# A change to a kernel

A Trainium2 kernel in raw Bass. Each change is traced through the code before it is run; then its result is given, and at the end why.

## The inputs

From the reference program:

~~~python
kernel_name = 'mk_prb_d2_jaxref_r8_c8ced8'
~~~

The reference program's inputs, by name, type and shape:

~~~text
L0_attn_x: float32 [2, 512, 256]
L0_attn_Wq: float32 [256, 128]
L0_attn_Wk: float32 [256, 128]
L0_attn_Wkg1: float32 [256, 16]
L0_attn_Wkg2: float32 [16, 128]
L0_attn_bkg2: float32 [128]
L0_attn_Wv: float32 [256, 256]
L0_attn_Wg: float32 [256, 256]
L0_attn_bg: float32 [256]
L0_attn_Wo: float32 [256, 256]
L0_attn_ln1_w: float32 [256]
L0_attn_ln2_w: float32 [256]
L0_attn_W1: float32 [256, 704]
L0_attn_W3: float32 [256, 704]
L0_attn_W2: float32 [704, 256]
L0_ffn_w_gate_up: float32 [2048, 256]
L0_ffn_w_proj: float32 [256, 1024]
L1_attn_w_qkv: float32 [256, 768]
L1_attn_b_qkv: float32 [768]
L1_attn_w_out: float32 [256, 256]
L1_attn_b_out: float32 [256]
L1_ffn_Wq: float32 [256, 256]
L1_ffn_Wk: float32 [256, 256]
L1_ffn_Wv: float32 [256, 256]
L1_ffn_Wo: float32 [256, 256]
L1_ffn_w_ln1: float32 [256]
L1_ffn_w_ln2: float32 [256]
L1_ffn_Wr: float32 [8, 256]
L1_ffn_Wg: float32 [8, 512, 256]
L1_ffn_Wu: float32 [8, 512, 256]
L1_ffn_Wd: float32 [8, 256, 512]
~~~

## The kernel

This version passes the check below. Parts that the changes do not touch are left out, as marked.

~~~python
import math
import numpy as np
import concourse.bass as bass
from concourse import mybir
from concourse.alu_op_type import AluOpType as ALU
F32 = mybir.dt.float32
F32R = mybir.dt.float32r
BF16 = mybir.dt.bfloat16
I32 = mybir.dt.int32
U32 = mybir.dt.uint32
ACT = mybir.ActivationFunctionType
AX = mybir.AxisListType
P = 128
D = 256
KC = D // P
CH = 512
NC = 2
TPC = CH // P
NT = NC * TPC
H = 16
HD = D // H
KD = 8
# ... lines 23 to 25 left out
SWH = sum(SW)
# ... lines 27 to 49 left out
CONST = [("ident", P), ("sel", 8 * P), ("selt", 15 * H), ("rope", TPC * 8), ("iota", 8), ("one", 2), ("mask", P)]
# ... lines 51 to 53 left out
    def tick(self, key):
        self.n += 1
        known = self.order.setdefault(key, self.n)
        assert known == self.n, (key, known, self.n)
        return self.sem, 1
    def upto(self, key):
        return self.sem, self.order.get(key, 1)
def build(nc, orders, w_pack, t_pack, c_pack, vec_pack, bias_pack, x_in, out):
    from contextlib import ExitStack
    ctx = ExitStack()
    with ctx:
# ... lines 65 to 82 left out
        ident = sb("ident", [P], F32)
# ... lines 84 to 86 left out
        maskf = sb("maskf", [P], F32)
        identb = sb("identb", [P], BF16)
        maskb = sb("maskb", [P], BF16)
        vec = sb("vec", [16], F32)
        bias = sb("bias", [1280], F32)
        X = sb("X", [NT, D], F32)
        XN = sb("XN", [NT, D], F32)
        XA = sb("XA", [NT, D], F32)
        XTh = sb("XTh", [KC, NC * CH], F32R)
        XTl = sb("XTl", [KC, NC * CH], F32R)
        x1_at = cursor[0]
        X1h = sb("X1h", [KC, NC * CH], F32R)
        X1l = sb("X1l", [KC, NC * CH], F32R)
# ... lines 100 to 103 left out
        hm = sb("hm", [3, CH], F32)
# ... lines 105 to 124 left out
        m1, _ = plan([("w1h", [2, SWH], F32R), ("w1l", [2, SWH], F32R), ("w3h", [2, SWH], F32R),
# ... lines 126 to 128 left out
        m3, _ = plan([("w2h", [6, D], F32R), ("w2l", [6, D], F32R)], qka_at)
# ... lines 130 to 140 left out
        L0 = {**r0, **m0, **m1, **m2, **m3, **m4, **m5, **m6}
# ... lines 142 to 146 left out
        qkv_w, _ = plan([("qkv0h", [2 * 768], F32R), ("qkv0l", [2 * 768], F32R), ("qkv1h", [2 * 768], F32R),
# ... lines 148 to 151 left out
        l1a, _ = plan([("P3", [2, 3, 4, CH], BF16)], o)
        l1c, o2 = plan([("qkt", [3, CH], F32), ("rr", [2, CH], F32), ("rt", [2, 32, 4], F32)], mlp_at)
        wo_w, _ = plan([("wo0h", [512], F32R), ("wo0l", [512], F32R), ("wo1h", [512], F32R), ("wo1l", [512], F32R),
                        ("wrh", [256], F32R), ("wrl", [256], F32R)], x1_at)
        pta, _ = plan([("PTa", [4, 1280], F32)], mlp_at)
        ew = []
        for s in range(2):
            q, _ = plan([(f"{w}{s}_{x}", [1024], F32R) for w in ("eg", "eu", "ed") for x in "hl"], slot_at[s])
            ew.append(q)
        L1 = {**l1, **l1a, **l1b, **l1c, **pta}
        CONSTS = 16 * (len(CONST) + 2)
        Wh, Wl = {}, {}
# ... lines 164 to 174 left out
        def flat(t):
            a = t[:]
            return a if len(a.shape) == 2 else a.rearrange("p a b -> p (a b)")
        def wv(t, n):
            return flat(t).rearrange("p (k n) -> p k n", n=n)
        banks = [ctx.enter_context(nc.psum_tensor(f"bank{i}", [P, CH], F32)) for i in range(8)]
        pieces = nc.dram_tensor("pieces", [4, 3, 512, CH], BF16).ap()
        s_const = sem("constants_loaded")
        s_x = [sem("x0_loaded"), sem("x1_loaded")]
        s_stg = [sem(f"stage{i}_loaded") for i in range(NSTG)]
# ... lines 185 to 192 left out
        mm = tally("products_done")
# ... lines 194 to 196 left out
        lo = tally("low_parts")
        proj = tally("projection_copied")
        dproj = tally("projection_taken")
        decay = tally("decay_ready")
        sgl = tally("silu_g_ready")
# ... lines 202 to 238 left out
        setup = tally("constants_cast")
# ... lines 240 to 250 left out
            return [s for s in range(len(steps)) if steps[s][0] == u]
        FF = [s for c in range(NC) for s in steps_of(("ff", c))]
        SWS = [s for c in range(NC) for s in steps_of(("sw", c))]
        MOE = [s for u in units if u[0] not in ("ff", "sw") for s in steps_of(u)]
        LAG = 2
# ... lines 256 to 267 stand in the diff
            if 0 <= i - 2 < N_GLA:
                ORDER.append(("read", i - 2))
            if last_in is not None:
                ORDER.append(("hm", last_in))
                last_in = None
            if i < N_GLA:
                ORDER.append(("rep", i))
            if i in ff_slot:
                last_in = ff_slot[i]
                ORDER.append(("in", last_in))
            if 0 <= i - 3 < N_GLA:
                ORDER.append(("red", i - 3))
            if i in ff_slot and last_in >= LAG:
                ORDER.append(("out", last_in - LAG))
                if (last_in - LAG) % FF_STEPS == FF_STEPS - 1:
                    ORDER.append(("ss", (last_in - LAG) // FF_STEPS))
# ... lines 284 to 292 stand in the diff
                [("wo", 1, 0), ("wo", 1, 1)], [("rms", 1, 0)], [("xat", 1, 0), ("xat", 1, 1)],
                [("swout", 0)], [("ln", 0, 0)], [("ln", 0, 1)], [("l1", 0, "xt", 0), ("l1", 0, "xt", 1)],
                [("l1", 0, "x1", 0), ("l1", 0, "x1", 1)]]
        for i, s in enumerate(SWS):
            ORDER += [("in", s), ("hm", s)]
            if i >= LAG:
                ORDER.append(("out", s - LAG))
# ... lines 300 to 323 left out
        after = {}
# ... lines 325 to 386 left out
        def stack(sp, n, h0=0, h1=H):
            for j in range(6):
                for dst, row, part in ((stacks[n % 2][0], 0, PIECE_Q[j]), (stacks[n % 2][1], 256, PIECE_K[j])):
                    src = pieces[n, part, row + HD * h0:row + HD * h1, :].rearrange("(h r) t -> r h t", r=HD)
                    sp.dma_start(dst[HD * j:HD * (j + 1), h0:h1, :], src).then_inc(s_stack[n % 2][h0 // 8], 16)
        @block.sync
        def _(sp):
            sp.dma_start(X[:, 0:TPC, :], x_in[0].rearrange("(t p) d -> p t d", p=P)).then_inc(s_x[0], 16)
            o = 0
            for (name, n), t in zip(CONST, (ident, L0["wf"], L0["selt"], rope, iota8, one, maskf)):
                src = c_pack[:, o:o + n]
                dst = flat(t)[:, 0:n]
                sp.dma_start(dst, src).then_inc(s_const, 16)
                o += n
            sp.dma_start(vec[:], vec_pack).then_inc(s_const, 16)
            sp.dma_start(bias[:], bias_pack).then_inc(s_const, 16)
            sp.dma_start(X[:, TPC:NT, :], x_in[1].rearrange("(t p) d -> p t d", p=P)).then_inc(s_x[1], 16)
            def load(j):
                if j >= NSTG:
                    sp.wait_ge(*w_split.upto(j - NSTG))
                _n, _c, m, src = JOBS[j]
                sp.dma_start(stg[:, j % NSTG, 0:m], w_pack[:, src:src + m]).then_inc(s_stg[j % NSTG], 16)
# ... lines 409 to 411 left out
            sp.wait_ge(*setup.upto("sel"))
            for i, p in enumerate(PIECES):
                if i >= 2:
                    sp.wait_ge(*t_abs.upto((PIECES[i - 2], 0)))
                sp.dma_start(L0["wf"][:, i % 2, :], t_pack[:, p * CH:(p + 1) * CH]).then_inc(s_wf[i % 2], 16)
            for j in range(n0, LAST_JOB["qkv1"] + 1):
                load(j)
            for n in range(4):
                sp.wait_ge(*p_l.upto(4 * n + 3))
                for pc in range(3):
                    sp.dma_start(pieces[n, pc].rearrange("(b r) t -> r b t", r=P), L1["P3"][:, n % 2, pc]).then_inc(s_pw, 16)
                if n == 0:
                    sp.wait_ge(s_pw, 48)
                    stack(sp, 0)
            sp.wait_ge(s_pw, 4 * 48)
            sp.wait_ge(*mm.upto(("v", N_TILES // 2 - 1)))
# ... lines 428 to 430 left out
            for n in (2, 3):
                for half in range(2):
                    sp.wait_ge(*mm.upto(("st", H * (n - 2) + 8 * half + 7, 2)))
# ... lines 434 to 436 left out
            for c in range(NC):
                for t in range(TPC):
                    sp.wait_ge(*ydone.upto(((("moe", NE - 1), c), t)))
                sp.dma_start(out[c].rearrange("(t p) d -> p t d", p=P), X[:, c * TPC:(c + 1) * TPC, :]).then_inc(s_out, 16)
            sp.wait_ge(s_out, 32)
        @block.tensor
        def _(pe):
            held = {}
            def claim(b, who, key):
                if b in held:
                    pe.wait_ge(*held[b][0].upto(held[b][1]))
                held[b] = (who, key)
# ... lines 449 to 452 left out
            def product(outap, terms, start=True, stop=True, **kw):
                n = len(terms)
                for i, (a, b_) in enumerate(terms):
                    last = nc.tensor.matmul(outap, a, b_, start=start and i == 0, stop=stop and i == n - 1, **kw)
                return last
            def feature(b, w, n, col, M, xh, xl, c):
                h_, l_ = wv(Wh[w], n), wv(Wl[w], n)
                cs = slice(c * CH, (c + 1) * CH)
                terms = []
                for k in range(KC):
                    terms += [(h_[:, k, col:col + M], xh[:, k, cs]), (h_[:, k, col:col + M], xl[:, k, cs]),
                              (l_[:, k, col:col + M], xh[:, k, cs])]
                return product(banks[b][0:M, :], terms)
            def token(outap, w, n, col, N, xh, xl, t, **kw):
                h_, l_ = wv(Wh[w], n), wv(Wl[w], n)
                ts = slice(t * P, (t + 1) * P)
                terms = []
                for k in range(KC):
                    terms += [(xh[:, k, ts], h_[:, k, col:col + N]), (xh[:, k, ts], l_[:, k, col:col + N]),
                              (xl[:, k, ts], h_[:, k, col:col + N])]
                return product(outap, terms, **kw)
# ... lines 474 to 489 stand in the diff
                        ("kg1", P, 0, lo, ("kg", 0, c)), ("q", P, 0, proj, ("q", c)), ("k", P, 0, dproj, ("k", c)),
                        ("v", D, 0, lo, ("v", 0, c, 0)), ("v", D, P, lo, ("v", 0, c, 1))]):
# ... lines 492 to 510 stand in the diff
                    last = nc.tensor.transpose(bb[:, q * P:(q + 1) * P], L0["wq"][:, PIECES.index(p) % 2, q * P:(q + 1) * P],
                                               identb[:])
                last.then_inc(*mm.tick(("tern", p)))
            def mlp_in(s, gb, ub):
                (kind, c), m, n = steps[s]
                for b, gate, who in ((gb, True, sgr), (ub, False, hmr)):
                    claim(b, who, s)
                    key = ("gate" if gate else "up", s)
                    cs = slice(c * CH, (c + 1) * CH)
                    if kind == "ff":
# ... lines 521 to 523 left out
                        terms = [(L0["wgu"][:, k, col:col + P], x[:, k, cs]) for k in range(KC) for x in (XTh, XTl)]
                        product(banks[b][:], terms).then_inc(*mm.tick(key))
                    elif kind == "sw":
                        feature(b, "w1" if gate else "w3", SWH, SWO[m], SW[m], X1h, X1l, c).then_inc(*mm.tick(key))
                    else:
                        feature(b, f"{'eg' if gate else 'eu'}{kind[1]}", EI, m * P, P, XTh, XTl, c).then_inc(*mm.tick(key))
            def mlp_out(s, yb):
# ... lines 531 to 537 left out
                M = SW[m] if kind == "sw" else P
# ... lines 539 to 572 left out
            def replicate(i):
                c, d = i // H, i % H
                if d == 0:
                    for h2 in range(2):
                        pe.wait_ge(*lo.upto(("v", 0, c, h2)))
                claim(d % 2, ug, i)
                cs = slice(c * CH, (c + 1) * CH)
                product(banks[d % 2][:], [(L0["sel"][:, d % 8, :], L0["VTh"][:, d // 8, cs]),
                                          (L0["sel"][:, d % 8, :], L0["VTl"][:, d // 8, cs])]).then_inc(*mm.tick(("rep", i)))
# ... lines 582 to 598 left out
            def qk_project(u):
# ... lines 600 to 602 left out
                if u % TPC == 0:
                    for k in range(KC):
                        pe.wait_ge(*lo.upto((("xt", "x1")[a], 1, c, k)))
# ... lines 606 to 662 left out
            def attend(q, j):
                n = q // 4
                c, a = n // 2, n % 2
                if j == 0:
# ... lines 667 to 672 left out
                    claim(6, o_sb, q)
# ... lines 674 to 678 left out
                                            pt[:, hh, PT_AT[j]:PT_AT[j] + w], start=j == 0, stop=j == 3,
                                            skip_group_check=True)
                if j == 3:
                    last.then_inc(*pv.tick(q))
            def attend_rows(q):
# ... lines 684 to 693 stand in the diff
                elif op == "tern2":
                    to_products(it[1])
                elif op == "in":
                    if it[1] in SWS and steps[it[1]][1] == 0:
                        c = steps[it[1]][0][1]
                        for k in range(KC):
                            pe.wait_ge(*lo.upto(("xat", 0, c, k)))
                        for w in ("w1", "w3"):
                            wait_w(w)
                    if it[1] in MOE and steps[it[1]][1] == 0:
                        (_, e), c = steps[it[1]][0]
                        for k in range(KC):
                            pe.wait_ge(*lo.upto(("mt", 1, c, k)))
# ... lines 707 to 721 left out
                elif op == "wo":
                    _, c, pr = it
                    wait_w("o")
                    for k in range(KC):
                        pe.wait_ge(*lo.upto(("got", 0, c, k)))
# ... lines 727 to 731 left out
                elif op == "l1":
                    _, c, v, k = it
# ... lines 734 to 753 left out
                elif op == "at":
                    _, n, k = it
                    pe.wait_ge(*tok.upto(("att", 4 * n + 3)))
                    claim(7, lo, ("at", n, k))
                    transposes(7, lambda t: XA[:, n // 2 * TPC + t, k * P:(k + 1) * P]).then_inc(*mm.tick(("at", n, k)))
                elif op == "wout":
                    _, n, pr = it
                    c, a = n // 2, n % 2
                    for k in range(KC):
                        pe.wait_ge(*lo.upto(("at", n, k)))
# ... lines 764 to 768 left out
                elif op == "mt":
                    _, c, k = it
# ... lines 771 to 773 left out
                elif op == "lg":
                    c = it[1]
                    for k in range(KC):
                        pe.wait_ge(*lo.upto(("mt", 1, c, k)))
                    wait_w("wr")
                    claim(7, proj, ("lg", c))
                    feature(7, "wr", P, 0, P, XTh, XTl, c).then_inc(*mm.tick(("lg", c)))
                elif op == "lgt":
                    c = it[1]
                    pe.wait_ge(*proj.upto(("lg", c)))
                    claim(7, dproj, ("lgt", c))
                    transposes(7, lambda t: L1["lgT"][:, t * P:(t + 1) * P]).then_inc(*mm.tick(("lgt", c)))
        @block.scalar
        def _(act):
            def link(ins):
                ins.then_inc(*act_chain.tick(act_chain.n))
                act.wait_ge(*act_chain.upto(act_chain.n - 1))
            def high(dst, b, key, scale=None, M=P):
                act.wait_ge(*mm.upto(key))
                src = banks[b][0:M, :]
                if scale is None:
                    ins = nc.scalar.copy(dst, src)
                else:
# ... lines 797 to 809 stand in the diff
                high(L0["KGh"][:], 0, ("kg", 0, c))
                act.wait_ge(*mm.upto(("q", c)))
# ... lines 812 to 829 stand in the diff
                if i < 8:
                    dst = L0["wgu"][:, :, 2 * i * P:(2 * i + 2) * P].rearrange("p k (r n) -> p r k n", n=P)
                    src = src.rearrange("p (r k n) -> p r k n", r=2, k=2)
                else:
# ... lines 834 to 837 left out
            def absolute(p):
                i = PIECES.index(p)
                act.wait_ge(s_wf[i % 2], 16 * (i // 2 + 1))
                if i >= 1:
                    act.wait_ge(*t_done.upto(PIECES[i - 1]))
                link(nc.scalar.copy(L0["wb"][:], L0["wf"][:, i % 2, :]))
                nc.scalar.activation(L0["ab"][:], L0["wb"][:], ACT.Abs).then_inc(*t_abs.tick((p, 0)))
                if i >= 2:
                    act.wait_ge(*t_sgn.upto(PIECES[i - 2]))
                nc.scalar.activation(L0["sgn"][:, i % 2, :], L0["wb"][:], ACT.Sign).then_inc(*t_abs.tick((p, 1)))
                act.wait_ge(*t_abs.upto((p, 1)))
            def mlp_gate(s, gb):
                (kind, c), m, n = steps[s]
                M = SW[m] if kind == "sw" else P
# ... lines 852 to 854 left out
                nc.scalar.activation(sg[0:M, s % 2, :], banks[gb][0:M, :], ACT.Silu).then_inc(*sgr.tick(s))
            def mlp_high(s):
                (kind, c), m, n = steps[s]
                M = SW[m] if kind == "sw" else P
# ... lines 859 to 861 left out
                nc.scalar.copy(ah[0:M, s % 3, :], hm[0:M, s % 3, :]).then_inc(*ahr.tick(s))
                if kind == "ff":
                    if s >= 1:
                        act.wait_ge(*(accr if s - 1 < FF_STEPS else accr2).upto(s - 1))
                    nc.scalar.activation(L0["sq"][:, 0, :], hm[:, s % 3, :], ACT.Square).then_inc(*sqr.tick(s))
# ... lines 867 to 875 left out
            def qk_scaled(u):
# ... lines 877 to 881 left out
                nc.scalar.copy(L1["qkt"][:, u % 3, D:2 * D], banks[u % 2][:, D:2 * D]).then_inc(*qk_act.tick(("qkt", u)))
            def exps(g):
# ... lines 884 to 889 left out
                        act.wait_ge(s_pw, 4 * 48)
                pt = L1["PTa" if q % 2 == 0 else "PTb"]
                for i_, (b, lo_, w) in enumerate(((3, 0, 512), (4, 512, 512), (5, 1024, 256))):
                    act.wait_ge(*mm.upto(("st", g, i_)))
# ... lines 894 to 900 stand in the diff
                elif op == "in":
                    mlp_gate(it[1], mlp_banks(it[1])[0])
                elif op == "hm":
                    mlp_high(it[1])
                elif op == "ot":
                    _, c, half = it
                    act.wait_ge(*red.upto(c * H + 8 * half + 7))
# ... lines 908 to 910 left out
                elif op == "gn" and it[2] == 0:
                    act.wait_ge(*tok.upto(("cen", it[1])))
                    nc.scalar.activation(flat(L0["otok"]), flat(L0["cen"]), ACT.Square).then_inc(*g_sq.tick(it[1]))
                elif op in ("got", "xat"):
                    _, c, k = it
                    high(X1h[:, k, c * CH:(c + 1) * CH], spare(c, k), (op, 0, c, k),
                         scale=None if op == "got" else vec[:, 2 + k:3 + k])
                elif op == "l1":
                    _, c, v, k = it
                    cs = slice(c * CH, (c + 1) * CH)
# ... lines 921 to 950 left out
                elif op == "at":
                    _, n, k = it
                    high(XTh[:, k, n // 2 * CH:(n // 2 + 1) * CH], 7, ("at", n, k))
                elif op == "mt":
                    _, c, k = it
                    high(XTh[:, k, c * CH:(c + 1) * CH], 7, ("mt", 1, c, k), scale=vec[:, 6 + k:7 + k])
                elif op == "lg":
                    act.wait_ge(*mm.upto(("lg", it[1])))
                    nc.scalar.copy(L1["lgT"][:], banks[7][:]).then_inc(*proj.tick(("lg", it[1])))
                elif op == "lgt":
                    act.wait_ge(*dproj.upto(("gap", it[1])))
                    nc.scalar.activation(small[:, 11, 0:TPC], small[:, 10, 0:TPC], ACT.Exp).then_inc(*gate_e.tick(it[1]))
        @block.vector
        def _(dve):
# ... lines 965 to 968 left out
            def link(ins):
                tell(ins)
                told()
# ... lines 972 to 986 left out
            def norm_stats(layer, c):
                stats(X, c)
                v, r1, vv, r2 = (small[:, i, 0:TPC] for i in range(4))
                link(nc.vector.tensor_scalar(v, mv[:, :, 1], EPS, None, ALU.add))
                rsqrt(r1, v, TPC, 4)
                link(nc.vector.tensor_tensor(vv, r1, r1, ALU.mult))
                link(nc.vector.tensor_tensor(vv, vv, mv[:, :, 1], ALU.mult))
                link(nc.vector.tensor_scalar(vv, vv, EPS, None, ALU.add))
                rsqrt(r2, vv, TPC, 4)
                link(nc.vector.tensor_tensor(r2, r2, r1, ALU.mult))
            def norm_rows(layer, c):
                r1, r2 = small[:, 1, 0:TPC], small[:, 3, 0:TPC]
                for t in range(TPC):
                    g = c * TPC + t
                    nc.vector.tensor_scalar(XN[:, g, :], X[:, g, :], mv[:, t, 0:1], r1[:, t:t + 1], ALU.subtract,
                                            ALU.mult).then_inc(*dve_chain.tick(dve_chain.n))
                    nc.vector.tensor_scalar(XA[:, g, :], X[:, g, :], mv[:, t, 0:1], r2[:, t:t + 1], ALU.subtract,
                                            ALU.mult).then_inc(*xn_ready.tick((layer, c, t)))
                dve.wait_ge(*xn_ready.upto((layer, c, TPC - 1)))
            def low(dst, b, hi_t, key, scale=None):
                dve.wait_ge(*hi.upto(key))
                if scale is None:
                    ins = nc.vector.tensor_tensor(dst, banks[b][:], hi_t.bitcast(F32), ALU.subtract)
# ... lines 1010 to 1054 stand in the diff
                scl, half, thr = small[:, 5, 0:G // 2].bitcast(BF16), small[:, 7, 0:G // 2].bitcast(BF16), small[:, 6, 0:G]
                g3 = lambda t: t[:].rearrange("p (g n) -> p g n", n=64)
                spread = lambda t: t.unsqueeze(2).broadcast_to([P, G, 64])
                dve.wait_ge(*t_abs.upto((p, 0)))
                link(nc.vector.tensor_reduce(thr, g3(L0["ab"]), AX.X, ALU.add))
                link(nc.vector.tensor_scalar(scl, thr, 1.0 / 64, 1e-8, ALU.mult, ALU.max))
                link(nc.vector.tensor_scalar(half, scl, 0.5, None, ALU.mult))
                link(nc.vector.tensor_tensor(g3(L0["ms"]), g3(L0["ab"]), spread(half), ALU.is_gt))
                link(nc.vector.tensor_tensor(g3(L0["ms"]), g3(L0["ms"]), spread(scl), ALU.mult))
                link(nc.vector.tensor_tensor(L0["dl"][:], L0["ms"][:], L0["ab"][:], ALU.subtract))
                if i >= 1:
                    dve.wait_ge(*t_sgn.upto(PIECES[i - 1]))
                nc.vector.tensor_tensor(L0["rs"][:], L0["ab"][:], L0["dl"][:], ALU.add).then_inc(*t_done.tick(p))
                dve.wait_ge(*t_done.upto(p))
            def mlp(s, ub):
                (kind, c), m, n = steps[s]
# ... lines 1071 to 1076 stand in the diff
                        dve.wait_ge(*sqr.upto(s - 3))
                nc.vector.tensor_tensor(hm[0:M, s % 3, :], sg[0:M, s % 2, :], banks[ub][0:M, :], ALU.mult).then_inc(*hmr.tick(s))
            def sum_squares(s):
                if s not in FF or steps[s][0][1] == 0 or s in squares_summed:
                    return
                squares_summed.add(s)
# ... lines 1083 to 1086 left out
                else:
                    dve.wait_ge(*accr2.upto(s - 1))
                    ins = nc.vector.tensor_tensor(L0["acc"][:, c, :], L0["acc"][:, c, :], L0["sq"][:, 0, :], ALU.add)
                ins.then_inc(*accr2.tick(s))
            squares_summed = set()
            def ff_out(c):
# ... lines 1093 to 1095 left out
                nc.vector.tensor_scalar(v, banks[4][:, 0:TPC], 1.0 / 1024, EPS_F32, ALU.mult, ALU.add).then_inc(*dproj.tick(("ss", c)))
                dve.wait_ge(*dproj.upto(("ss", c)))
                rsqrt(r, v, TPC, 4)
                for t in range(TPC):
                    g = c * TPC + t
                    nc.vector.scalar_tensor_tensor(X[:, g, :], banks[6 + t // 2][:, t % 2 * D:(t % 2 + 1) * D], r[:, t:t + 1],
                                                   X[:, g, :], ALU.mult, ALU.add).then_inc(*ydone.tick((u, t)))
# ... lines 1103 to 1110 stand in the diff
                    .then_inc(*ug.tick(i))
            def gla_scan(i):
                c = i // H
                dve.wait_ge(*ug.upto(i))
                if i >= 2:
                    dve.wait_ge(*qs.upto(i - 2))
                nc.vector.tensor_tensor_scan(L0["S"][:, i % 2, :], L0["AT"][:, c * CH:(c + 1) * CH], L0["U"][:, i % 3, :], 0.0,
                                             ALU.mult, ALU.add).then_inc(*sc.tick(i))
            def rows_in(c, pr):
                dve.wait_ge(*mm.upto(("otok", c, pr)))
                nc.vector.tensor_copy(L0["otok"][:, 2 * pr:2 * pr + 2, :].rearrange("p t d -> p (t d)"),
                                      banks[spare(c, pr)][:]).then_inc(*dproj.tick(("otok", c, pr)))
            def group_norm(c, stage):
# ... lines 1124 to 1127 left out
                if stage == 0:
                    for pr in range(2):
                        dve.wait_ge(*dproj.upto(("otok", c, pr)))
# ... lines 1131 to 1143 left out
                else:
                    link(nc.vector.tensor_tensor(nat(L0["cen"]), nat(L0["cen"]), wide(rs_), ALU.mult))
                    for pr in range(2):
                        dve.wait_ge(*sgl.upto((c, pr)))
                    nc.vector.tensor_tensor(L0["cen"][:], L0["cen"][:], XA[:, c * TPC:(c + 1) * TPC, :], ALU.mult)\
                        .then_inc(*tok.tick(("got", c)))
            def rms_rows(c, dst, key):
# ... lines 1151 to 1155 left out
                for t in range(TPC):
                    tell(nc.vector.tensor_scalar(dst[:, t, :], XA[:, c * TPC + t, :], r[:, t:t + 1], None, ALU.mult)) \
                        if t < TPC - 1 else \
                        nc.vector.tensor_scalar(dst[:, t, :], XA[:, c * TPC + t, :], r[:, t:t + 1], None, ALU.mult)\
                        .then_inc(*tok.tick((key, c)))
            def sw_out(c):
                u = ("sw", c)
                for pr in range(2):
                    dve.wait_ge(*y.upto(steps_of(u)[-1]))
                    t0 = c * TPC + 2 * pr
                    link(nc.vector.tensor_tensor(XA[:, t0:t0 + 2, :], banks[6 + pr][:].rearrange("p (t d) -> p t d", t=2),
                                                 XA[:, t0:t0 + 2, :], ALU.add))
                    for i in range(2):
# ... lines 1169 to 1175 stand in the diff
                if u >= 2:
                    dve.wait_ge(*p_l.upto(u - 2))
                nc.vector.tensor_tensor(b4(L1["rr"][:, u % 2, :]), b4(banks[4 + u % 2][:]), part3(u, 0), ALU.subtract)\
                    .then_inc(*p_r.tick(u))
            def v_rows(u):
                n, pr = u // TPC, u // 2
                a, t0 = n % 2, n // 2 * TPC + u % TPC - 1
                dve.wait_ge(*mm.upto(("v", pr)))
                dst = L1[f"Va{a}"][:, t0:t0 + 2, :, 0:HD]
                src = banks[6 + pr % 2][:].rearrange("p (t h d) -> p t h d", t=2, h=H)
                if a == 0:
                    for i in range(2):
                        ins = nc.vector.tensor_tensor(dst[:, i], src[:, i],
# ... lines 1189 to 1194 left out
            def qk_rows(u):
# ... lines 1196 to 1203 left out
                for dst, src, w in ((rt[:, 0], qv[:, :, 0:4], wide(0, 4)), (rt[:, 1, :, 0:2], qv[:, :, 2:4], wide(4, 2)),
                                    (rt[:, 1, :, 2:4], qv[:, :, 0:2], wide(6, 2))):
                    nc.vector.tensor_tensor(dst, src, w, ALU.mult).then_inc(*dve_chain.tick(dve_chain.n))
                dve.wait_ge(*dve_chain.upto(dve_chain.n - 1))
                nc.vector.tensor_tensor(qv[:, :, 0:4], rt[:, 0], rt[:, 1], ALU.add).then_inc(*tok.tick(("qkt", u)))
# ... lines 1209 to 1246 left out
            def out_rows(n, pr):
# ... lines 1248 to 1251 left out
                t0 = c * TPC + 2 * pr
                src = banks[7][:].rearrange("p (t d) -> p t d", t=2)
                dst, add = ((X, X), (XA, XN))[a]
                nc.vector.tensor_tensor(dst[:, t0:t0 + 2, :], src, add[:, t0:t0 + 2, :], ALU.add)\
                    .then_inc(*dproj.tick(("wout", n, pr)))
            def router(c):
                dve.wait_ge(*mm.upto(("lgt", c)))
                nc.vector.tensor_copy(L1["lgs"][:], banks[7][:].rearrange("p (t n) -> p t n", n=P)[:, :, 0:8])\
                    .then_inc(*dproj.tick(("lgt", c)))
                dve.wait_ge(*dproj.upto(("lgt", c)))
# ... lines 1262 to 1267 left out
                nc.vector.tensor_tensor(small[:, 10, 0:TPC], m8[:, :, 1], m8[:, :, 0], ALU.subtract).then_inc(*dproj.tick(("gap", c)))
# ... lines 1269 to 1276 left out
                for t in range(TPC):
                    tell(nc.vector.tensor_scalar(w1_[:, t], iota8[:], idx[:, t, 0:1], p1[:, t:t + 1], ALU.is_equal, ALU.mult))
                    tell(nc.vector.tensor_scalar(w2_[:, t], iota8[:], idx[:, t, 1:2], p2[:, t:t + 1], ALU.is_equal, ALU.mult))
                told()
                link(nc.vector.tensor_tensor(cw[:, c * TPC:(c + 1) * TPC, :], w1_, w2_, ALU.add))
            def moe_out(u):
                (_, e), c = u
# ... lines 1284 to 1286 left out
                    dve.wait_ge(*ydone.upto(((("moe", e - 1), c), TPC - 1)))
                for t in range(TPC):
                    g = c * TPC + t
                    nc.vector.scalar_tensor_tensor(X[:, g, :], banks[yb + t // 2][:, t % 2 * D:(t % 2 + 1) * D],
# ... lines 1291 to 1297 stand in the diff
                elif op == "tern0":
                    quantize(it[1])
                elif op == "hm":
                    mlp(it[1], mlp_banks(it[1])[1])
                    sum_squares(it[1] - 1)
                elif op == "ss":
                    sum_squares(NC * FF_STEPS - 1 if it[1] == 1 else -1)
# ... lines 1305 to 1311 left out
                elif op in ("got", "xat"):
                    _, c, k = it
                    cs = slice(c * CH, (c + 1) * CH)
                    low(X1l[:, k, cs], spare(c, k), X1h[:, k, cs], (op, 0, c, k),
                        scale=None if op == "got" else vec[:, 2 + k:3 + k])
                elif op == "wo":
                    _, c, pr = it
                    dve.wait_ge(*mm.upto(("wo", c, pr)))
                    t0 = c * TPC + 2 * pr
                    nc.vector.tensor_tensor(XA[:, t0:t0 + 2, :], banks[spare(c, pr)][:].rearrange("p (t d) -> p t d", t=2),
                                            XN[:, t0:t0 + 2, :], ALU.add).then_inc(*dproj.tick(("wo", c, pr)))
                elif op == "rms":
                    for pr in range(2):
                        dve.wait_ge(*dproj.upto(("wo", it[1], pr)))
# ... lines 1326 to 1330 left out
                elif op == "l1":
                    _, c, v, k = it
                    cs = slice(c * CH, (c + 1) * CH)
# ... lines 1334 to 1350 left out
                elif op == "at":
                    _, n, k = it
                    cs = slice(n // 2 * CH, (n // 2 + 1) * CH)
# ... lines 1354 to 1356 left out
                elif op == "xm":
                    c = it[1]
                    for pr in range(2):
                        dve.wait_ge(*dproj.upto(("wout", 2 * c + 1, pr)))
# ... lines 1361 to 1366 left out
                elif op == "mt":
                    _, c, k = it
                    cs = slice(c * CH, (c + 1) * CH)
# ... lines 1370 to 1375 left out
        def _(pool):
            def split_job(j):
# ... lines 1378 to 1381 left out
                nc.gpsimd.tensor_scalar(h_, src, 1.0, 0.0, ALU.mult, ALU.add).then_inc(*pool_chain.tick(pool_chain.n))
# ... lines 1383 to 1390 left out
            def sign(p):
# ... lines 1392 to 1394 left out
                if i >= 2:
                    pool.wait_ge(*mm.upto(("tern", PIECES[i - 2])))
                nc.gpsimd.tensor_tensor(L0["wq"][:, i % 2, :], L0["rs"][:], L0["sgn"][:, i % 2, :], ALU.mult)\
                    .then_inc(*t_sgn.tick(p))
            def mlp(s):
                (kind, c), m, n = steps[s]
                M = SW[m] if kind == "sw" else P
                pool.wait_ge(*ahr.upto(s))
                nc.gpsimd.tensor_tensor(al[0:M, s % 3, :], hm[0:M, s % 3, :], ah[0:M, s % 3, :].bitcast(F32),
                                        ALU.subtract).then_inc(*alr.tick(s))
                if kind == "ff" and c == 0:
                    pool.wait_ge(*sqr.upto(s))
                    if m == 0:
                        ins = nc.gpsimd.tensor_scalar(L0["acc"][:, c, :], L0["sq"][:, 0, :], 1.0, 0.0, ALU.mult, ALU.add)
                    else:
                        pool.wait_ge(*accr.upto(s - 1))
                        ins = nc.gpsimd.tensor_tensor(L0["acc"][:, c, :], L0["acc"][:, c, :], L0["sq"][:, 0, :], ALU.add)
                    ins.then_inc(*accr.tick(s))
            def read_out(i):
                c = i // H
# ... lines 1415 to 1422 stand in the diff
            for it in ORDER:
                op = it[0]
                if op == "tern1":
                    sign(it[1])
                elif op == "read":
                    read_out(it[1])
                elif op == "hm":
                    mlp(it[1])
                elif op == "w":
                    if it[1] == "w2":
                        pool.wait_ge(*red.upto(N_GLA - 1))
                    elif it[1] in ("w1", "w3"):
                        pool.wait_ge(*y.upto(FF[-1]))
                    elif it[1] in ("wo0", "wo1", "wr"):
                        pool.wait_ge(*mm.upto(("v", N_TILES // 2 - 1)))
                    else:
                        pool.wait_ge(*mm.upto(("st", 3 * H - 1, 2)))
# ... lines 1440 to 1466 left out
                elif op == "ew":
                    _, e, k = it
# ... lines 1469 to 1471 left out
def pack_inputs(inp):
# ... lines 1473 to 1500 left out
    pr = f["L0_ffn_w_proj"].reshape(2, P, 1024).transpose(1, 0, 2).reshape(P, -1)
    t_pack = np.concatenate([gu, pr], 1)
    vec = np.zeros((P, 16), np.float32)
# ... lines 1504 to 1509 left out
def constants():
    ident = np.eye(P, dtype=np.float32)
    r = np.arange(P)
    sel = (r[:, None, None] == (np.arange(8)[None, :, None] * H + (r // KD)[None, None, :])).astype(np.float32)
# ... lines 1514 to 1525 left out
def kernel(**inputs):
    import concourse.bacc as _bacc
    from concourse.bass_utils import run_bass_kernel_spmd as _run
    w_pack, t_pack, vec, bias = pack_inputs(inputs)
# ... lines 1530 to 1545 left out
~~~

## The check

Each version is built for the chip and then run in the instruction-level simulator with its race detector on. The run must end, and the outputs must be finite and agree with the reference within bounds. A version can fail by a data race, a semaphore race, a deadlock, NaN or inf, wrong values, a read of memory that it has not written, or a refusal by the build. The simulator fills memory that was never written with NaN and refuses most reads of bytes that still belong to an earlier tile.

## Change 1, to the kernel above

~~~diff
--- before.py
+++ after.py
@@ -256,12 +256,22 @@
         n1 = len(SWS) // 2
         PIECES = [0, 4, 8, 10, 1, 5, 2, 6, 9, 11, 3, 7]
         N_GLA = NC * H
-        ff_slot = {6 + 29 * s // 20: s for s in FF}
+        ff_slot = {4 + 3 * s // 2: s for s in FF}
         later = {10: [("ot", 0, 0)], 18: [("ot", 0, 1)], 20: [("otok", 0, 0)], 21: [("otok", 0, 1)], 22: [("gn", 0, 0)],
                  23: [("gn", 0, 1)], 24: [("gn", 0, 2)], 25: [("got", 0, 0)], 26: [("got", 0, 1), ("ot", 1, 0)],
                  27: [("wo", 0, 0)], 28: [("wo", 0, 1)], 29: [("rms", 0, 0)], 31: [("xat", 0, 0)], 32: [("xat", 0, 1)],
                  34: [("ot", 1, 1)]}
-        ORDER, last_in = [], None
+        def pieces_at(slot):
+            return [(f"tern{stage}", PIECES[slot - stage]) for stage in (2, 1, 0) if 0 <= slot - stage < len(PIECES)]
+        T_AHEAD = 3
+        ORDER = [("norm", 0, 0), ("norm", 0, 1), ("norm", 1, 0), ("tr", 0), ("norm", 1, 1), ("cast",), ("proj", 0), ("tr", 1),
+                 ("z", 0)] + pieces_at(0) + [("e1", 0), ("proj", 1), ("sp", 0)] + pieces_at(1)
+        ORDER += [("z", 1)] + pieces_at(2) + [("e1", 1)]
+        later[0] = [("sp", 1)]
+        for c in range(NC):
+            for pr in range(2):
+                later[1 + 2 * c + pr] = [("silug", c, pr)]
+        last_in = None
         for i in range(N_GLA + 3):
             if 0 <= i - 1 < N_GLA:
                 ORDER.append(("scan", i - 1))
@@ -284,9 +294,7 @@
             if i - 1 in ff_slot and ff_slot[i - 1] == FF[-1]:
                 ORDER += [("out", s) for s in FF[-LAG:]] + [("ss", NC - 1)]
                 ORDER += [("w", n) for n in ("w1", "w3")]
-            for stage in (2, 1, 0):
-                if 0 <= i - stage < len(PIECES):
-                    ORDER.append((f"tern{stage}", PIECES[i - stage]))
+            ORDER += pieces_at(i + T_AHEAD)
             ORDER += later.get(i, [])
         ORDER.append(("w", "w2"))
         tail = [[("otok", 1, 0), ("otok", 1, 1)], [("gn", 1, 0)], [("gn", 1, 1)], [("gn", 1, 2), ("got", 1, 0), ("got", 1, 1)],
@@ -474,16 +482,16 @@
             def wait_w(name):
                 pe.wait_ge(*w_split.upto(LAST_JOB[name]))
             pe.wait_ge(s_const, CONSTS)
-            for c in range(NC):
+            def rows_to_features(c):
                 for t in range(TPC):
                     pe.wait_ge(*xn_ready.upto((0, c, t)))
                 for v, src in (("xt", XN), ("x1", XA)):
                     for k in range(KC):
-                        b = c * 4 + (v == "x1") * 2 + k
+                        b = (v == "x1") * 2 + k
                         key = (v, 0, c, k)
                         claim(b, lo, key)
                         transposes(b, lambda t: src[:, c * TPC + t, k * P:(k + 1) * P]).then_inc(*mm.tick(key))
-            for c in range(NC):
+            def project(c):
                 for k in range(KC):
                     pe.wait_ge(*lo.upto(("x1", 0, c, k)))
                 for b, (w, n, col, who, key) in enumerate([
@@ -492,19 +500,20 @@
                     wait_w(w)
                     claim(b, who, key)
                     feature(b, w, n, col, P, X1h, X1l, c).then_inc(*mm.tick(key))
+                wait_w("kg2")
+                pe.wait_ge(*lo.upto(("kg", 0, c)))
+                claim(7, dproj, ("z", c))
+                product(banks[7][:], [(Wh["kg2"][:], L0["KGh"][:]), (Wh["kg2"][:], L0["KGl"][:]),
+                                      (Wl["kg2"][:], L0["KGh"][:])]).then_inc(*mm.tick(("z", c)))
                 wait_w("g")
                 for pr in range(2):
                     claim(5 + pr, dproj, ("g", c, pr))
                     for i in range(2):
                         last = token(banks[5 + pr][:, i * D:(i + 1) * D], "g", D, 0, D, X1h, X1l, c * TPC + 2 * pr + i)
                     last.then_inc(*mm.tick(("g", c, pr)))
-                wait_w("kg2")
-                pe.wait_ge(*lo.upto(("kg", 0, c)))
-                claim(7, dproj, ("z", c))
-                product(banks[7][:], [(Wh["kg2"][:], L0["KGh"][:]), (Wh["kg2"][:], L0["KGl"][:]),
-                                      (Wl["kg2"][:], L0["KGh"][:])]).then_inc(*mm.tick(("z", c)))
             def to_products(p):
                 pe.wait_ge(*t_sgn.upto(p))
+                pe.wait_ge(*setup.upto("identb"))
                 claim(3, t_put, p)
                 bb = banks[3][:].bitcast(BF16)
                 for q in range(4):
@@ -684,10 +693,15 @@
                 pe.wait_ge(*o_sb.upto(q))
                 claim(7, tok, ("att", q))
                 transposes(7, lambda t: L1["Osb"][:, t * P:(t + 1) * P]).then_inc(*mm.tick(("ott", q)))
-            pe.wait_ge(*setup.upto("sel"))
             for it in ORDER:
                 op = it[0]
-                if op == "rep":
+                if op == "tr":
+                    rows_to_features(it[1])
+                elif op == "proj":
+                    project(it[1])
+                elif op == "rep":
+                    if it[1] == 0:
+                        pe.wait_ge(*setup.upto("sel"))
                     replicate(it[1])
                 elif op == "red":
                     reduce(it[1])
@@ -797,13 +811,7 @@
                     ins = nc.scalar.activation(dst, src, ACT.Copy, scale=scale)
                 ins.then_inc(*hi.tick(key))
             act.wait_ge(s_const, CONSTS)
-            for c in range(NC):
-                cs = slice(c * CH, (c + 1) * CH)
-                for k in range(KC):
-                    high(XTh[:, k, cs], c * 4 + k, ("xt", 0, c, k))
-                for k in range(KC):
-                    high(X1h[:, k, cs], c * 4 + 2 + k, ("x1", 0, c, k), scale=vec[:, k:k + 1])
-            for c in range(NC):
+            def project(c):
                 cs = slice(c * CH, (c + 1) * CH)
                 if c == 1:
                     act.wait_ge(*mm.upto(("z", 0)))
@@ -812,18 +820,6 @@
                 nc.scalar.copy(L0["QT"][:, cs], banks[1][:]).then_inc(*proj.tick(("q", c)))
                 high(L0["VTh"][:, 0, cs], 3, ("v", 0, c, 0))
                 high(L0["VTh"][:, 1, cs], 4, ("v", 0, c, 1))
-                act.wait_ge(*dproj.upto(("z", c)))
-                link(nc.scalar.activation(L0["U"][:, 1, :], L0["U"][:, 0, :], ACT.Abs))
-                nc.scalar.activation(L0["U"][:, 1, :], L0["U"][:, 1, :], ACT.Exp, scale=-1.0).then_inc(*decay.tick(("e", c)))
-                act.wait_ge(*dproj.upto(("e1", c)))
-                nc.scalar.activation(L0["U"][:, 1, :], L0["U"][:, 1, :], ACT.Ln).then_inc(*decay.tick(("ln", c)))
-                act.wait_ge(*dproj.upto(("sp", c)))
-                nc.scalar.activation(L0["AT"][:, cs], L0["U"][:, 1, :], ACT.Exp, scale=-1.0 / 16).then_inc(*decay.tick(("a", c)))
-            for c in range(NC):
-                for pr in range(2):
-                    act.wait_ge(*dproj.upto(("g", c, pr)))
-                    v = XA[:, c * TPC + 2 * pr:c * TPC + 2 * pr + 2, :]
-                    nc.scalar.activation(v, v, ACT.Silu).then_inc(*sgl.tick((c, pr)))
             def put(i):
                 act.wait_ge(*mm.upto(("tern", i)))
                 src = banks[3][:].bitcast(BF16)[:, 0:CH]
@@ -894,7 +890,33 @@
                     nc.scalar.activation(pt[:, g % 4, lo_:lo_ + w], banks[b][:, 0:w], ACT.Exp).then_inc(*ex.tick((g, i_)))
             for it in ORDER:
                 op = it[0]
-                if op == "tern0":
+                if op == "tr":
+                    c = it[1]
+                    cs = slice(c * CH, (c + 1) * CH)
+                    for k in range(KC):
+                        high(XTh[:, k, cs], k, ("xt", 0, c, k))
+                    for k in range(KC):
+                        high(X1h[:, k, cs], 2 + k, ("x1", 0, c, k), scale=vec[:, k:k + 1])
+                elif op == "proj":
+                    project(it[1])
+                elif op == "z":
+                    act.wait_ge(*dproj.upto(("z", it[1])))
+                    link(nc.scalar.activation(hm[:, 1, :], hm[:, 0, :], ACT.Abs))
+                    nc.scalar.activation(hm[:, 1, :], hm[:, 1, :], ACT.Exp, scale=-1.0).then_inc(*decay.tick(("e", it[1])))
+                elif op == "e1":
+                    act.wait_ge(*dproj.upto(("e1", it[1])))
+                    nc.scalar.activation(hm[:, 1, :], hm[:, 1, :], ACT.Ln).then_inc(*decay.tick(("ln", it[1])))
+                elif op == "sp":
+                    c = it[1]
+                    act.wait_ge(*dproj.upto(("sp", c)))
+                    nc.scalar.activation(L0["AT"][:, c * CH:(c + 1) * CH], hm[:, 1, :], ACT.Exp, scale=-1.0 / 16)\
+                        .then_inc(*decay.tick(("a", c)))
+                elif op == "silug":
+                    _, c, pr = it
+                    act.wait_ge(*dproj.upto(("g", c, pr)))
+                    v = XA[:, c * TPC + 2 * pr:c * TPC + 2 * pr + 2, :]
+                    nc.scalar.activation(v, v, ACT.Silu).then_inc(*sgl.tick((c, pr)))
+                elif op == "tern0":
                     absolute(it[1])
                 elif op == "tern2":
                     put(it[1])
@@ -1010,45 +1032,19 @@
                 else:
                     ins = nc.vector.scalar_tensor_tensor(dst, banks[b][:], scale, hi_t.bitcast(F32), ALU.mult, ALU.subtract)
                 ins.then_inc(*lo.tick(key))
-            for c in range(NC):
-                dve.wait_ge(s_x[c], 16)
-                norm_stats(0, c)
-                norm_rows(0, c)
-            dve.wait_ge(s_const, CONSTS)
-            nc.vector.tensor_copy(identb[:], ident[:]).then_inc(*setup.tick("identb"))
-            nc.vector.tensor_copy(maskb[:], maskf[:]).then_inc(*setup.tick("maskb"))
-            nc.vector.tensor_copy(flat(L0["sel"]), flat(L0["wf"])[:, 0:8 * P]).then_inc(*setup.tick("sel"))
-            for c in range(NC):
-                cs = slice(c * CH, (c + 1) * CH)
-                for k in range(KC):
-                    low(XTl[:, k, cs], c * 4 + k, XTh[:, k, cs], ("xt", 0, c, k))
-                for k in range(KC):
-                    low(X1l[:, k, cs], c * 4 + 2 + k, X1h[:, k, cs], ("x1", 0, c, k), scale=vec[:, k:k + 1])
-            for c in range(NC):
+            def project(c):
                 cs = slice(c * CH, (c + 1) * CH)
                 low(L0["KGl"][:], 0, L0["KGh"][:], ("kg", 0, c))
                 dve.wait_ge(*mm.upto(("k", c)))
                 nc.vector.tensor_scalar(L0["KT"][:, cs], banks[2][:], HD ** -0.5, None, ALU.mult).then_inc(*dproj.tick(("k", c)))
                 low(L0["VTl"][:, 0, cs], 3, L0["VTh"][:, 0, cs], ("v", 0, c, 0))
                 low(L0["VTl"][:, 1, cs], 4, L0["VTh"][:, 1, cs], ("v", 0, c, 1))
-                for pr in range(2):
-                    dve.wait_ge(*mm.upto(("g", c, pr)))
-                    t0 = c * TPC + 2 * pr
-                    nc.vector.tensor_tensor(XA[:, t0:t0 + 2, :], banks[5 + pr][:].rearrange("p (t d) -> p t d", t=2),
-                                            bias[:, 0:D].unsqueeze(1).broadcast_to([P, 2, D]), ALU.add)\
-                        .then_inc(*dproj.tick(("g", c, pr)))
-                dve.wait_ge(*mm.upto(("z", c)))
-                if c == 1:
-                    dve.wait_ge(*decay.upto(("a", 0)))
-                nc.vector.tensor_scalar(L0["U"][:, 0, :], banks[7][:], vec[:, 8:9], None, ALU.add).then_inc(*dproj.tick(("z", c)))
-                dve.wait_ge(*dproj.upto(("z", c)))
-                nc.vector.tensor_scalar(L0["U"][:, 2, :], L0["U"][:, 0, :], -1.0, 0.0, ALU.mult, ALU.max)\
-                    .then_inc(*dproj.tick(("neg", c)))
-                dve.wait_ge(*decay.upto(("e", c)))
-                nc.vector.tensor_scalar(L0["U"][:, 1, :], L0["U"][:, 1, :], 1.0, None, ALU.add).then_inc(*dproj.tick(("e1", c)))
-                dve.wait_ge(*decay.upto(("ln", c)))
-                nc.vector.tensor_tensor(L0["U"][:, 1, :], L0["U"][:, 1, :], L0["U"][:, 2, :], ALU.add)\
-                    .then_inc(*dproj.tick(("sp", c)))
+            def gate_rows(c, pr):
+                dve.wait_ge(*mm.upto(("g", c, pr)))
+                t0 = c * TPC + 2 * pr
+                nc.vector.tensor_tensor(XA[:, t0:t0 + 2, :], banks[5 + pr][:].rearrange("p (t d) -> p t d", t=2),
+                                        bias[:, 0:D].unsqueeze(1).broadcast_to([P, 2, D]), ALU.add)\
+                    .then_inc(*dproj.tick(("g", c, pr)))
             G = CH // 64
             def quantize(p):
                 i = PIECES.index(p)
@@ -1071,6 +1067,8 @@
                 M = SW[m] if kind == "sw" else P
                 dve.wait_ge(*mm.upto(("up", s)))
                 dve.wait_ge(*sgr.upto(s))
+                if s == 0:
+                    dve.wait_ge(*decay.upto(("a", NC - 1)))
                 if s >= 3:
                     dve.wait_ge(*alr.upto(s - 3))
                     if steps[s - 3][0][0] == "ff":
@@ -1103,8 +1101,9 @@
             def gla_update(i):
                 c = i // H
                 dve.wait_ge(*mm.upto(("rep", i)))
-                if i == 0:
-                    dve.wait_ge(*decay.upto(("a", NC - 1)))
+                if i % H == 0:
+                    dve.wait_ge(*decay.upto(("a", c)))
+                    dve.wait_ge(*dproj.upto(("k", c)))
                 if i >= 3:
                     dve.wait_ge(*sc.upto(i - 3))
                 nc.vector.tensor_tensor(L0["U"][:, i % 3, :], L0["KT"][:, c * CH:(c + 1) * CH], banks[i % 2][:], ALU.mult)\
@@ -1169,7 +1168,6 @@
                         nc.vector.tensor_tensor(X[:, t0 + i, :], X[:, t0 + i, :], XA[:, t0 + i, :], ALU.add)\
                             .then_inc(*ydone.tick((u, 2 * pr + i)))
                 dve.wait_ge(*ydone.upto((u, TPC - 1)))
-            dve.wait_ge(*setup.upto("sel"))
             def part_rest(u):
                 dve.wait_ge(*p_h.upto(u))
                 b4 = lambda t_: t_.rearrange("p (b n) -> p b n", b=4)
@@ -1291,7 +1289,45 @@
                                                    cw[:, g, e:e + 1], X[:, g, :], ALU.mult, ALU.add).then_inc(*ydone.tick((u, t)))
             for it in ORDER:
                 op = it[0]
-                if op == "scan":
+                if op == "norm":
+                    _, c, stage = it
+                    if stage == 0:
+                        dve.wait_ge(s_x[c], 16)
+                    (norm_stats if stage == 0 else norm_rows)(0, c)
+                elif op == "cast":
+                    nc.vector.tensor_copy(identb[:], ident[:]).then_inc(*setup.tick("identb"))
+                    nc.vector.tensor_copy(maskb[:], maskf[:]).then_inc(*setup.tick("maskb"))
+                    nc.vector.tensor_copy(flat(L0["sel"]), flat(L0["wf"])[:, 0:8 * P]).then_inc(*setup.tick("sel"))
+                elif op == "tr":
+                    c = it[1]
+                    cs = slice(c * CH, (c + 1) * CH)
+                    if c == 0:
+                        dve.wait_ge(s_const, CONSTS)
+                    for k in range(KC):
+                        low(XTl[:, k, cs], k, XTh[:, k, cs], ("xt", 0, c, k))
+                    for k in range(KC):
+                        low(X1l[:, k, cs], 2 + k, X1h[:, k, cs], ("x1", 0, c, k), scale=vec[:, k:k + 1])
+                elif op == "proj":
+                    project(it[1])
+                elif op == "z":
+                    c = it[1]
+                    dve.wait_ge(*mm.upto(("z", c)))
+                    if c == 1:
+                        dve.wait_ge(*decay.upto(("a", 0)))
+                    nc.vector.tensor_scalar(hm[:, 0, :], banks[7][:], vec[:, 8:9], None, ALU.add).then_inc(*dproj.tick(("z", c)))
+                    dve.wait_ge(*dproj.upto(("z", c)))
+                    nc.vector.tensor_scalar(hm[:, 2, :], hm[:, 0, :], -1.0, 0.0, ALU.mult, ALU.max)\
+                        .then_inc(*dproj.tick(("neg", c)))
+                    gate_rows(c, 0)
+                    gate_rows(c, 1)
+                elif op == "e1":
+                    dve.wait_ge(*decay.upto(("e", it[1])))
+                    nc.vector.tensor_scalar(hm[:, 1, :], hm[:, 1, :], 1.0, None, ALU.add).then_inc(*dproj.tick(("e1", it[1])))
+                elif op == "sp":
+                    dve.wait_ge(*dproj.upto(("neg", it[1])))
+                    dve.wait_ge(*decay.upto(("ln", it[1])))
+                    nc.vector.tensor_tensor(hm[:, 1, :], hm[:, 1, :], hm[:, 2, :], ALU.add).then_inc(*dproj.tick(("sp", it[1])))
+                elif op == "scan":
                     gla_scan(it[1])
                 elif op == "rep":
                     gla_update(it[1])
@@ -1415,8 +1451,8 @@
                 pool.wait_ge(*sc.upto(i))
                 if i >= 2:
                     pool.wait_ge(*red.upto(i - 2))
-                if i == 0:
-                    pool.wait_ge(*proj.upto(("q", 1)))
+                if i % H == 0:
+                    pool.wait_ge(*proj.upto(("q", c)))
                 nc.gpsimd.tensor_tensor(L0["QS"][:, i % 2, :], L0["QT"][:, c * CH:(c + 1) * CH], L0["S"][:, i % 2, :],
                                         ALU.mult).then_inc(*qs.tick(i))
             qkv_jobs = [j for j in range(len(JOBS)) if JOBS[j][0] in ("qkv0", "qkv1")]
~~~

### Trace

1. Hunks in order.
 - Schedule: `ff_slot` becomes `4 + 3*s//2`. `pieces_at` and `T_AHEAD = 3` are new. ORDER gets a prologue of norm, tr, cast, proj, z, e1 and sp. `later[0..4]` gains ("sp",1) and silug. The ternary stages run three slots earlier.
 - Tensor: the transposes use banks 0-3 for both c. `project(c)` does z (bank 7) before g (banks 5, 6). `to_products` waits for "identb". The "sel" wait moves to rep 0.
 - Scalar: setup is split into ops, and the scratch `L0["U"]` becomes `hm`.
 - Vector: the same split; `mlp` waits at s == 0; `gla_update` waits per c; the wait on "sel" is dropped.
 - Pool: `read_out` waits on `proj` ("q", c) at each i % H == 0.

2. Do all engines see one order? Prologue: norm 00, norm 01, norm 10, tr 0, norm 11, cast, proj 0, tr 1, z 0, tern0 of piece 0, e1 0, proj 1, sp 0, slot 1 pieces, z 1, slot 2 pieces, e1 1. The loop then starts at i = 0. Each printed tally concerned (mm, hi, lo, proj, dproj, decay, sgl) is still ticked by one engine, so a key gives one count on one queue.

3. Banks in tr 1. PE claims bank 0, held by (lo, kg 0); bank 1 by (proj, q 0); bank 2 by (dproj, k 0); bank 3 by (lo, v 0 0). All four consumers are in the vector and scalar `project(0)`, which precedes tr 1 on both queues and needs only products PE has already issued. `lo` follows `hi`, since `low` waits `hi.upto(key)`, so the scalar read is over too. In proj 1, banks 0-3 wait for the lo ticks of tr 1 and bank 4 for lo v 0. Bank 7 waits for dproj ("z", 0) and banks 5, 6 for dproj ("g", 0, pr); all three are ticked in vector z 0, ahead of vector proj 1. Neither a collision nor a cycle appears here.

4. Could the prologue lock up?
 - Vector z 0 waits mm z 0 and g 0, which PE issues in proj 0.
 - Scalar z 0 waits dproj z 0. Vector tern0(0) waits `t_abs`, issued by scalar after z 0.
 - Scalar e1 0 waits dproj e1 0, which vector gives after decay ("e", 0).
 - Vector proj 1 waits hi kg 1. Scalar proj 1 first waits mm z 0, already issued.
 - Vector sp 0 waits decay ("ln", 0), before scalar proj 1. Scalar sp 0 waits dproj sp 0.
 - Vector z 1 waits decay ("a", 0), from scalar sp 0.
 Every edge points backward in ORDER. The piece DMA waits for setup "sel", from cast, which needs only tr 0 and s_const. The chain drains.

5. KGh and KGl have one buffer each. PE z 0 reads both; scalar rewrites KGh for c = 1 only after `act.wait_ge(*mm.upto(("z", 0)))`, and vector writes KGl after hi kg 1. PE z 0 had itself waited lo kg 0, so the vector read of the old KGh is finished as well.

6. `hm` as scratch: row 0 is z, row 1 the exp/ln, row 2 the negated part. For c = 1, vector rewrites rows 0 and 2 only after decay ("a", 0), which follows dproj ("sp", 0), the last vector read of row 2. Scalar rewrites row 1 after dproj z 1, which follows the same wait. Within one c, sp waits "neg" and "ln" explicitly, and Abs to Exp is a `link`. All of this is SBUF with fp32 operands, legal for both engines.

7. Does the feed-forward overwrite `hm` too early? Its first write is s = 0, at ("hm", 0) in slot 5. `if s == 0: dve.wait_ge(*decay.upto(("a", NC - 1)))` covers sp 1, placed in slot 0. Steps s = 1 and s = 2 write rows 1 and 2 later on the same queue. That closes the reuse.

8. The scan's inputs. rep 0 now precedes sp 1. `gla_update(0)` waits decay ("a", 0) and dproj ("k", 0); AT columns 512-1023 are written meanwhile by scalar, disjoint from the columns read. At i = 16 it waits ("a", 1) and ("k", 1). Pool waits q 0 at 0 and q 1 at 16. `replicate` at d == 0 waits both lo v halves. `U` is written first by `gla_update`, in slots 0, 1, 2, before each scan.

9. Are the ternary weights there in time? Position n in PIECES has tern2 at slot n + 2, so at i = n - 1. s = 0 and 1 need pieces 0 and 4 (positions 0, 1), put by i = 0; the inputs come at slots 4 and 5. s = 2 (slot 7) needs positions 4, 5, put by i = 4. s = 4 (slot 10) needs positions 6, 7, put by 6. s = 6 (slot 13) needs positions 10, 11, put by 10. Output 0 at slot 7 needs pieces 8 and 10 (positions 2, 3), put by 2. The feed-forward moves earlier by at most two slots and the pieces by three, so none is late. `PIECES` is fully covered by slots 0-2 plus i + 3.

10. The slots 4, 5, 7, 8, ..., 25, 26 are distinct, so the dict drops no step. The last, s = 15, is at 26; its hm is at 27, and there the two last outs, ("ss", 1) and the w1/w3 loads follow. Pool still waits `y.upto(FF[-1])` before w1. Claims for the outs and for `spare` banks are partly left out; the bank waits come from `held`, built in the new PE order.

11. Statistics: norm 10 overwrites `mv` and `small` after `norm_rows(0,0)` ended with a wait on xn_ready. Vector tr 0 lies between norm 10 and norm 11 and touches neither. `quantize` uses small rows 5-7 only after norm 11.

12. XA: `gate_rows(0, pr)` overwrites rows that PE transposed in tr 0, and it waits mm g 0, later in mm. For c = 1 the same holds through g 1. silug sits in slots 1-4 and waits dproj g; `group_norm` still waits `sgl`.

13. The removed waits. s_const on vector moved into tr 0, before cast and before `vec` is used. identb: `to_products` waits for it. maskb and sel: PE waits "sel" at rep 0, and vector waits mm rep 0, so later readers behind these are ordered. The wf overwrite still waits "sel" on the sync queue.

14. Early quantising now writes wb, ab, ms, dl, rs, sgn and wq while projection 1 is still on PE. Whether any shares bytes with projection weights depends on the left-out `plan` lines. wgu itself is written by `put` after mm tern, hence after both projections. Nothing printed shows an overlap.

15. Weighing: no printed line yields a fault. The riskiest new access is the reuse of `hm` between the decay chain and the feed-forward, closed by the wait on decay ("a", NC - 1) at s == 0. The remaining doubt is the unseen memory plan under the earlier quantising. The forecast is a pass.

Verdict before the run: it passes the check (chance of passing: 82 in 100).

### Result

The version passed the check.

## Why change 1 passed

A near version deadlocked:

~~~text
DeadlockException: Deadlock detected!
simulate(): machine quiescent with 49 timeline(s) still parked — deadlock:
  core 0 I-10252: parked on SemWait { wait: SyncWait { sync_type: semaphore, id: 129, ant_name: Some("ternary_weights"), wait_mode: sem_ge_imm, wait_value: Some(1), wait_reg: None }, receive_overhead_ns: 8 }
  core 0 I-192: parked on SemWait { wait: SyncWait { sync_type: semaphore, id: 128, ant_name: Some("ternary_abs"), wait_mode: sem_ge_imm, wait_value: Some(1), wait_reg: None }, receive_overhead_ns: 0 }
[cut]
~~~

From that version to this one:

~~~diff
--- before.py
+++ after.py
@@ -488,5 +488,5 @@
                 for v, src in (("xt", XN), ("x1", XA)):
                     for k in range(KC):
-                        b = c * 4 + (v == "x1") * 2 + k
+                        b = (v == "x1") * 2 + k
                         key = (v, 0, c, k)
                         claim(b, lo, key)
@@ -895,7 +895,7 @@
                     cs = slice(c * CH, (c + 1) * CH)
                     for k in range(KC):
-                        high(XTh[:, k, cs], c * 4 + k, ("xt", 0, c, k))
+                        high(XTh[:, k, cs], k, ("xt", 0, c, k))
                     for k in range(KC):
-                        high(X1h[:, k, cs], c * 4 + 2 + k, ("x1", 0, c, k), scale=vec[:, k:k + 1])
+                        high(X1h[:, k, cs], 2 + k, ("x1", 0, c, k), scale=vec[:, k:k + 1])
                 elif op == "proj":
                     project(it[1])
@@ -1305,7 +1305,7 @@
                         dve.wait_ge(s_const, CONSTS)
                     for k in range(KC):
-                        low(XTl[:, k, cs], c * 4 + k, XTh[:, k, cs], ("xt", 0, c, k))
+                        low(XTl[:, k, cs], k, XTh[:, k, cs], ("xt", 0, c, k))
                     for k in range(KC):
-                        low(X1l[:, k, cs], c * 4 + 2 + k, X1h[:, k, cs], ("x1", 0, c, k), scale=vec[:, k:k + 1])
+                        low(X1l[:, k, cs], 2 + k, X1h[:, k, cs], ("x1", 0, c, k), scale=vec[:, k:k + 1])
                 elif op == "proj":
                     project(it[1])
~~~

The easiest place to break is `("tr", 1)`, which stands before `("z", 0)` in ORDER but after `("proj", 0)`. When tensor reaches it, banks 5 and 6 are held for dproj ("g", 0, pr) and bank 7 for dproj ("z", 0). All three are ticked in vector's z 0, which comes after vector's tr 1. `b = (v == "x1") * 2 + k` keeps the transposes in banks 0 to 3, whose holders (lo kg, proj q, dproj k, lo v) are all ticked in `project(0)`, earlier on both queues.

The near version's `b = c * 4 + (v == "x1") * 2 + k` gives banks 4 to 7 for c = 1. Bank 4 (lo v 0 1) is released. The claim of bank 5 for ("xt", 0, 1, 1) waits for dproj ("g", 0, 0); scalar's `high` waits for that transpose, vector's `low` waits for scalar's `hi`, and vector never reaches z 0. That closes a cycle.

The printed waits, on "ternary_weights" and "ternary_abs" for 1, are likely downstream: no ternary stage starts behind the blocked tr 1. The message does not print the pair. The deciding rule comes from the code: a claim waits on the bank's last reader, which must not stand behind the claimant's own consumer. In the starting kernel both transposes ran before any projection, so banks 4 to 7 had no holder.

On a chip. No chip run of this version is shown, and a pass in the simulator leaves that open.

The trace in hindsight. The forecast was right. Step 3 decided it: it lists the holders of banks 0 to 3 at tr 1 and places each release in `project(0)`; step 4 then follows the remaining prologue edges.

Step 4 is false at "which needs only tr 0 and s_const": `("norm", 1, 1)` also stands between tr 0 and cast on the vector queue. No deadlock follows.

The recounted slots of steps 7, 9 and 10 agree: s = 0 enters at 4 with its hm at 5, s = 15 enters at 26 with its hm at 27, and position n is put at i = n - 1. Steps 9, 10 and 14 leaned on left-out lines (piece mapping, claims, `plan`); the pass settles the memory overlap doubt of step 14 for the simulator only.

To carry over. When setup stages are interleaved into one shared order, list the holder of each PSUM bank at every claim and check that its release stands before the claiming stage's consumer on the releasing engine's queue.
